# A change to a kernel

A Trainium2 kernel in raw Bass. Each change is traced through the code before it is run; then its result is given, and at the end why.

## The inputs

From the reference program:

~~~python
kernel_name = 'mk_xattn_seq_d1_seqx_r8_e6c2ed'
_drawn_inputs = setup_inputs
def setup_inputs(seed: int=0):
    np.random.seed(seed)
    _w = jnp.asarray
    def _rec_inputs():
        import jax
        import jax.numpy as jnp
        _rk = jax.random.key(seed)
        x = -0.0002928 + 1 * jax.random.normal(jax.random.fold_in(_rk, 1), (16, 100, 128), jnp.float32)
        _lenS = 100 - jax.random.randint(jax.random.fold_in(_rk, 7), (16,), 0, max(1, 100 // 4) + 1, jnp.int32)
        _lenS2 = 1444 - jax.random.randint(jax.random.fold_in(_rk, 8), (16,), 0, max(1, 1444 // 4) + 1, jnp.int32)
        _ctx_1024P = jax.random.normal(jax.random.fold_in(_rk, 11), (16, 16, 128), jnp.float32)
        _ctx_1024c = jax.random.dirichlet(jax.random.fold_in(_rk, 511), 0.3 * jnp.ones((16,), jnp.float32), (16, 1444))
        _ctx_1024t = jnp.einsum('bsk,bkd->bsd', _ctx_1024c, _ctx_1024P)
        _ctx_1024t = _ctx_1024t * jax.lax.rsqrt(jnp.mean(jnp.square(_ctx_1024t)) + 1e-12) * 0.953939
        ctx_1024 = -1.39393e-06 + 0.999914 * (_ctx_1024t + 0.3 * jax.random.normal(jax.random.fold_in(_rk, 611), (16, 1444, 128), jnp.float32))
        return (x, ctx_1024)
    x, ctx_1024 = _rec_inputs()
    def _L0_xattn_setup():
        import jax, jax.numpy as jnp
        import numpy as np
        B, L, D_E = (2, 256, 128)
        H, D_Q = (16, 64)
        EPS = 1e-05
        key = jax.random.key(seed)
        ks = jax.random.split(key, 12)
        s_in = 1.0 / np.sqrt(D_E)
        s_mid = 1.0 / np.sqrt(H * D_Q)
        return {'pre_q': jax.random.normal(ks[0], (B, L, D_E), jnp.float32), 'pre_k': jax.random.normal(ks[1], (B, L, D_E), jnp.float32), 'Wq': jax.random.normal(ks[2], (D_E, H * D_Q), jnp.float32) * s_in, 'bq': jnp.zeros((H * D_Q,), jnp.float32), 'Wk': jax.random.normal(ks[3], (D_E, H * D_Q), jnp.float32) * s_in, 'bk': jnp.zeros((H * D_Q,), jnp.float32), 'Wv': jax.random.normal(ks[4], (D_E, H * D_Q), jnp.float32) * s_in, 'bv': jnp.zeros((H * D_Q,), jnp.float32), 'Wo': jax.random.normal(ks[5], (H * D_Q, D_E), jnp.float32) * s_mid, 'bo': jnp.zeros((D_E,), jnp.float32), 'gamma': jnp.ones((D_E,), jnp.float32), 'beta': jnp.zeros((D_E,), jnp.float32)}
    _L0_xattn_all = _L0_xattn_setup()
    _L0_xattn_in = {k: v for k, v in _L0_xattn_all.items() if k in ('Wq', 'bq', 'Wk', 'bk', 'Wv', 'bv', 'Wo', 'bo', 'gamma', 'beta')}
    del _L0_xattn_all
    return {'x': x, 'ctx_1024': ctx_1024, 'L0_xattn_Wq': _L0_xattn_in['Wq'], 'L0_xattn_bq': _L0_xattn_in['bq'], 'L0_xattn_Wk': _L0_xattn_in['Wk'], 'L0_xattn_bk': _L0_xattn_in['bk'], 'L0_xattn_Wv': _L0_xattn_in['Wv'], 'L0_xattn_bv': _L0_xattn_in['bv'], 'L0_xattn_Wo': _L0_xattn_in['Wo'], 'L0_xattn_bo': _L0_xattn_in['bo'], 'L0_xattn_gamma': _L0_xattn_in['gamma'], 'L0_xattn_beta': _L0_xattn_in['beta']}
def setup_inputs(seed=0):
    import zlib
    import numpy as np
    out = dict(_drawn_inputs(seed))
    spreads = {'L0_xattn_bq': (0.0, 0.417),
     'L0_xattn_bk': (0.0, 0.8),
     'L0_xattn_bv': (0.0, 0.1),
     'L0_xattn_bo': (0.0, 0.1),
     'L0_xattn_gamma': (1.0, 0.2),
     'L0_xattn_beta': (0.0, 0.1)}
    factors = {}
    for name, (base, spread) in spreads.items():
        noise = np.random.default_rng([zlib.crc32(name.encode()), seed]).standard_normal(out[name].shape)
        drawn = base * np.exp(spread * noise) if base else spread * noise
        out[name] = jnp.asarray(drawn.astype(out[name].dtype))
    for name, factor in factors.items():
        out[name] = (out[name] * factor).astype(out[name].dtype)
    return out
~~~

## The kernel

This version passes the check below. Parts that the changes do not touch are left out, as marked.

~~~python
from contextlib import ExitStack
import concourse.bass as bass
from concourse import mybir
ALU = mybir.AluOpType
ACT = mybir.ActivationFunctionType
AX = mybir.AxisListType
F32 = mybir.dt.float32
F16 = mybir.dt.float16
P = 128
HEAD_DIM = 64
EPS = 1e-5
C_RANGE = 2.0 ** 5
# ... lines 13 to 16 left out
def cross_attention_kernel(nc, x, ctx_in, Wq, bq, Wk, bk, Wv, bv, Wo, bo, gamma, beta, out):
    B, QL, D = x.shape
    KL = ctx_in.shape[1]
    H = Wq.shape[1] // HEAD_DIM
    D_H = H * HEAD_DIM
    PAIRS = H // 2
    ROWS = H * QL
    KT = -(-KL // P)
    KTAIL = KL - (KT - 1) * P
    assert 3 * KTAIL <= P and B % 2 == 0
    WHOLE, HALF = divmod(ROWS, P)
    assert HALF == P // 2
    IN_PAIR = 2 * WHOLE + 1
    MIXED = WHOLE
    SEGS = WHOLE + 1
    N = IN_PAIR * (B // 2)
# ... lines 33 to 39 stand in the diff
    HG = 4
    NG = H // HG
    XG = 4
    NX = B // XG
    RING = 8
    P32S = 2
    UNSCALES = 4
    SCALE = float(HEAD_DIM) ** -0.5
    G_AT = 1
# ... lines 49 to 69 left out
    def segments_before(n):
        pair, i = divmod(n, IN_PAIR)
        return 2 * SEGS * pair + i + (1 if i > MIXED else 0)
    def window(n):
        pair, i = divmod(n, IN_PAIR)
        return (2 * pair, i) if i < MIXED else (2 * pair + 1, i - MIXED)
    def halves(n):
        return 16 * (n // 2 + 1)
    with ExitStack() as es:
        def sb(name, shape, dt=F32):
            return es.enter_context(nc.sbuf_tensor(name, shape, dt))
        def sem(name):
            return es.enter_context(nc.semaphore(name))
# ... lines 83 to 90 stand in the diff
        ct_lo = sb("ct_lo", [P, 2, KT * P], F16)
        c_raw = sb("c_raw", [P, 2, KT, D])
        ident = sb("ident", [P, P])
        early_sb = sb("early_sb", [P, 4, PAIRS, P])
        w_t = [early_sb[:, i] for i in range(3)]
        bv_wide = early_sb[:, 3]
        a16 = early_sb[:, 0:2].rearrange("p i c e -> p (i c e)").bitcast(F16).rearrange(
            "p (h i d) -> p h i d", i=2, d=P)
        x16 = early_sb[:, 2:4].rearrange("p i c e -> p (i c e)").bitcast(F16)[:, 0:2 * B * QL].rearrange(
# ... lines 100 to 102 left out
        ax_parts = sb("ax_parts", [P, 2, NG])
        ax_max = sb("ax_max", [P, 2])
        ax_top = sb("ax_top", [P, 2])
        ax_un = sb("ax_un", [P, 2])
        ax_scale = sb("ax_scale", [P, 2])
        g_un = sb("g_un", [P, 1])
        rows_sb = sb("rows_sb", [1, 3, P])
        ones_row = sb("ones_row", [1, P])
        table = sb("table", [P, 1])
        x_sb = sb("x_sb", [QL, B, D])
        xT = sb("xT", [P, B, QL])
        a_sb = sb("a_sb", [P, H, P])
        m_sb = sb("m_sb", [P, H, P])
        gb_sb = sb("gb_sb", [P, H])
        gb_b = sb("gb_b", [P, 2, H])
        g_un_b = sb("g_un_b", [P, 2])
# ... lines 119 to 125 stand in the diff
        g_raw = sb("g_raw", [P, H, QL])
        g_hi = sb("g_hi", [P, 2, ROWS], F16)
        g_lo = sb("g_lo", [P, 2, ROWS], F16)
        p32 = sb("p32", [P, P32S, SCOREW])
        bq_pairs = sb("bq_pairs", [P, PAIRS, 2])
        nmax = sb("nmax", [P, RING])
        psums = sb("psums", [P, RING])
        rsum = sb("rsum", [P, RING])
        rinv = sb("rinv", [P, RING])
# ... lines 135 to 137 left out
        z = sb("z", [QL, 2, D])
# ... lines 139 to 143 left out
        zn = sb("zn", [QL, 2, D])
        zg = sb("zg", [QL, 2, D])
        y = sb("y", [QL, 2, D])
        ps = es.enter_context(nc.psum_tensor("ps", [P, 8, 512], F32))
        O_BANK, JOB_BANK = 6, 7
# ... lines 149 to 155 left out
        s_top = sem("context_max_spread")
        s_axt = sem("ax_max_spread")
        s_ctop = sem("context_max_on_every_partition")
# ... lines 159 to 175 left out
        s_axa = sem("ax_max")
        s_axu = sem("ax_unscale_ready")
        s_axs = sem("ax_scale_ready")
        s_16h = sem("ax_hi_ready")
        s_16s = sem("ax_scaled")
        s_16 = sem("ax_split")
# ... lines 182 to 187 left out
        s_cs = sem("context_scaled")
        s_cl = sem("context_lo_ready")
# ... lines 190 to 205 left out
        s_th = [sem(f"p_hi_transposed{i}") for i in range(2)]
        s_tl = [sem(f"p_lo_transposed{i}") for i in range(2)]
        s_pv = sem("pv_ready")
        s_ot = sem("o_t_ready")
        s_fin = sem("output_projected")
        s_z = sem("residual_added")
        s_st = sem("stats_ready")
        s_ag = sem("mean_var_ready")
        s_vp = sem("var_plus_eps_ready")
        s_rd = sem("rstd_ready")
        s_zn = sem("normed_ready")
        s_zg = sem("gamma_applied")
        s_y = sem("y_ready")
# ... lines 219 to 239 stand in the diff
        def context_landed(b):
            return 16 * LOADS * (b // 2 + 1)
        def emptied(eng, k):
            if k in BY_VECTOR:
                eng.wait_ge(s_evd, BY_VECTOR.index(k) + 1)
            else:
                eng.wait_ge(s_eva, BY_SCALAR.index(k) + 1)
        def split(bank, n, w):
            return bank[:, 0:n * w].rearrange("p (n w) -> p n w", w=w)
        block = es.enter_context(nc.Block())
        @block.sync
        def _(sp):
            def load_context(b, g):
                a, e = TG * g, min(TG * g + TG, KT - 1)
                par = b % 2
                whole = ctx_in[b:b + 1, a * P:e * P, :].rearrange("o (t p) d -> p (o t) d", p=P)
                sp.dma_start(c_raw[:, par, a:e, :], whole).then_inc(s_c[par], 16)
                if g == NT - 1:
                    tail = ctx_in[b:b + 1, (KT - 1) * P:KL, :].rearrange("o p d -> p o d")
                    for i in range(3):
                        sp.dma_start(c_raw[i * KTAIL:(i + 1) * KTAIL, par, KT - 1:KT, :], tail).then_inc(s_c[par], 16)
            for half in range(2):
                cols = slice(half * D_H // 2, (half + 1) * D_H // 2)
                sp.dma_start(w_raw[0][:, cols], Wq[:, cols]).then_inc(s_w[0][half], 16)
            sp.wait_ge(s_zero, 1)
            for g in range(NT):
                load_context(0, g)
            sp.dma_start(x_sb[:, 0:XG, :], x[0:XG, :, :].rearrange("b q d -> q b d")).then_inc(s_x[0], 16)
            for half in range(2):
                cols = slice(half * D_H // 2, (half + 1) * D_H // 2)
                sp.dma_start(w_raw[2][:, cols], Wv[:, cols]).then_inc(s_w[2][half], 16)
            for g in range(NT):
                load_context(1, g)
            sp.dma_start(x_sb[:, XG:B, :], x[XG:B, :, :].rearrange("b q d -> q b d")).then_inc(s_x[1], 16)
            def transpose_context_hi(b):
                par = b % 2
                sp.wait_ge(s_chi, NT * (b + 1))
                if b > 1:
                    sp.wait_ge(s_sc, last_tile(b - 2) + 1)
                sp.dma_start_transpose(ct_hi[:, par, :].rearrange("p (t k) -> p t k", k=P),
                                       c_hi[:, par, :, :].rearrange("p t d -> p (t d)")).then_inc(s_cth[par], 16)
            def transpose_context_lo(b):
                par = b % 2
                if b == 0:
                    sp.wait_ge(s_clf, NT)
                else:
                    sp.wait_ge(s_cl, NT * b)
                if b > 1:
                    sp.wait_ge(s_sc, last_tile(b - 2) + 1)
                sp.dma_start_transpose(ct_lo[:, par, :].rearrange("p (t k) -> p t k", k=P),
                                       c_lo[:, par, :, :].rearrange("p t d -> p (t d)")).then_inc(s_ctl[par], 16)
# ... lines 291 to 306 stand in the diff
            transpose_context_hi(0)
            transpose_context_lo(0)
            for n in range(N + 1):
                if n >= 1:
                    transpose_lo(n - 1)
                if n == N:
                    break
                transpose_hi(n)
                w, r = window(n)
                if LOAD_AT <= r < LOAD_AT + NT and w + 2 < B:
                    if r == LOAD_AT:
                        sp.wait_ge(s_chl, w + 1)
                    load_context(w + 2, r - LOAD_AT)
                if r == CT_HI_AT and w + 1 < B:
                    transpose_context_hi(w + 1)
                if r == CT_LO_AT and w + 1 < B:
                    transpose_context_lo(w + 1)
                if r == STORE_AT and w >= 2:
                    store(w - 2)
            store(B - 2)
            store(B - 1)
            for par in range(2):
                sp.wait_ge(s_out[par], 16 * (B // 2))
# ... lines 330 to 340 stand in the diff
            def project_queries(bank, b, g):
                for c in range(HG):
                    mm = pe.matmul(bank[:, c * QL:(c + 1) * QL], a_sb[:, HG * g + c, :], xT[:, b, :],
                                   start=True, stop=True)
                return mm
            def project_queries_16(bank, b, g):
                for c in range(HG):
                    for a_part, x_part in ((0, 0), (1, 0), (0, 1)):
                        mm = pe.matmul(bank[:, c * QL:(c + 1) * QL], a16[:, HG * g + c, a_part, :], x16[:, b, x_part, :],
                                       start=(a_part + x_part == 0), stop=(x_part == 1))
                return mm
            def project_out(bank, par, heads):
                for h in heads:
                    mm = pe.matmul(bank[0:QL, 0:P], o_t[:, par, h * QL:(h + 1) * QL], m_sb[:, h, :],
                                   start=(h == 0), stop=(h == H - 1), skip_group_check=True)
                return mm
            def transpose_weights(i, half, k):
                bank = take(k)
                pe.wait_ge(s_w[i][half], 16)
                for c in range(4):
                    col = (4 * half + c) * P
                    mm = pe.transpose(bank[:, c * P:(c + 1) * P], w_raw[i][:, col:col + P], ident[:, :])
                mm.then_inc(s_fill, 1)
            def transpose_x(g, k):
                bank = take(k)
                pe.wait_ge(s_x[0 if g == 0 else 1], 16)
                for c in range(XG):
                    mm = pe.transpose(bank[:, c * QL:(c + 1) * QL], x_sb[:, XG * g + c, :], ident[0:QL, 0:QL])
                return mm
            def head_products_by_two(lhs, rhs, g, k):
                even, odd = take(k), take(k + 1)
                for c in range(HG):
                    h = 2 * HG * (g // 2) + 2 * c
# ... lines 374 to 379 left out
            def head_products(lhs, rhs, g, k):
                bank = take(k)
                for c, h in enumerate(range(H)[every_other(g)]):
                    mm = pe.matmul(bank[:, c * P:(c + 1) * P], lhs[half_rows(h), h // 2, :],
                                   rhs[half_rows(h), h // 2, :], start=True, stop=True)
                mm.then_inc(s_fill, 1)
            def query_bias(bank):
                pe.wait_ge(s_bq, 32)
                for c in range(PAIRS):
                    mm = pe.matmul(bank[:, XG * QL + 2 * c:XG * QL + 2 * c + 2], w_t[1][:, c, :], bq_pairs[:, c, :],
                                   start=True, stop=True)
                return mm
            def spread(column):
                return column.to_broadcast([P, P])
            def spread_context_max(bank, b):
                pe.wait_ge(s_cm, b + 1)
                pe.matmul(bank[:, 0:P], spread(c_max[:, NT:NT + 1]), ident[:, :], start=True, stop=True).then_inc(s_top, 1)
# ... lines 397 to 403 stand in the diff
                pe.transpose(ps[:, JOB_BANK, 0:P], ident[:, :], ident[:, :])
            for half in range(2):
                for i in range(2):
                    transpose_weights(i, half, 2 * half + i)
            for k in range(4):
                emptied(pe, k)
            head_products_by_two(w_t[0], w_t[1], 0, J_A)
            query_bias(take(J_X))
            head_products_by_two(w_t[0], w_t[1], 2, J_A + 2)
            transpose_x(0, J_X).then_inc(s_fill, 1)
            spread_context_max(job_bank(J_G + 2), 0)
            for k in (J_A, J_A + 1, J_X):
                emptied(pe, k)
            for g in range(NG):
                if g == 2:
                    emptied(pe, J_A + 2)
                    emptied(pe, J_A + 3)
                    pe.wait_ge(s_ctop, 1)
                project_queries(take(J_G + g), 0, g).then_inc(s_fill, 1)
# ... lines 423 to 433 left out
            def once(k):
                if k in (J_V0, J_V1):
                    transpose_weights(2, 0 if k == J_V0 else 1, k)
                elif k in J_M:
                    if k == J_M0:
                        emptied(pe, J_V0)
                        emptied(pe, J_V1)
                        pe.wait_ge(s_wo, 16)
                    head_products(w_t[2], wo_sb, J_M.index(k), k)
                elif k == J_R:
                    pe.wait_ge(s_gv, 2 * NG)
                    bias_rows(k)
                else:
                    transpose_x(1 + (J_X1, J_X2, J_X3).index(k), k).then_inc(s_fill, 1)
            def scores(n):
                bank = 3 * (n % 2)
                for b, row, rows, at in segments(n):
                    if n == first_tile(b):
                        pe.wait_ge(s_cth[b % 2], 16 * (b // 2 + 1))
                    g = (row + rows - 1) // (HG * QL)
                    if b == 0 and g == 0:
                        pe.wait_ge(s_gf, 1)
                    elif row == 0 or g > (row - 1) // (HG * QL):
                        pe.wait_ge(s_gs, NG * b + g)
# ... lines 458 to 461 left out
                for part in range(3):
                    for k in range(3):
                        a, e = KEYW * k, min(KEYW * k + KEYW, KL)
                        for b, row, rows, at in segments(n):
                            if part == 2 and k == 0 and n == first_tile(b):
                                pe.wait_ge(s_ctl[b % 2], 16 * (b // 2 + 1))
                            g = (g_hi, g_lo, g_hi)[part][:, b % 2, row:row + rows]
                            ct = (ct_hi, ct_hi, ct_lo)[part][:, b % 2, a:e]
                            mm = pe.matmul(ps[at:at + rows, bank + k, 0:e - a], g, ct, start=(part == 0), stop=(part == 2))
                mm.then_inc(s_sc, 1)
            def weigh(n):
                par = n % 2
                for i, (b, row, rows, at) in enumerate(segments(n)):
                    out_t = ps[:, O_BANK, at:at + rows]
                    if n > 0:
                        pe.wait_ge(s_ot, segments_before(n))
                    if n == first_tile(b):
                        pe.wait_ge(s_chl, b + 1)
# ... lines 480 to 491 stand in the diff
                bank = ps[:, JOB_BANK, :]
                for k in ONCE.get(n, ()):
                    once(k)
# ... lines 495 to 516 stand in the diff
                    if g == 0:
                        if w == 1:
                            emptied(pe, J_R)
                            for k in J_M:
                                emptied(pe, k)
                        if b < B:
                            pe.wait_ge(s_gv, NG * b)
                        else:
                            pe.wait_ge(s_z, B - 2)
                        pe.wait_ge(s_ot, SEGS * w)
                    mm = project_out(bank, (w - 1) % 2, range(HG * g, HG * (g + 1)))
                    if g == NG - 1:
                        mm.then_inc(s_fin, 1)
                if r == TOP_AT and w + 2 < B:
# ... lines 531 to 537 stand in the diff
            for n in range(N + LAG):
                if n < N:
                    if n == 0:
                        for k in (J_X, J_G, J_G + 1):
                            emptied(pe, k)
                    if n == 1:
                        for k in (J_A + 1, J_G + 2, J_G + 3):
# ... lines 545 to 551 stand in the diff
                    job(n)
                else:
                    if n == N:
                        pe.wait_ge(s_z, B - 1)
                    pe.wait_ge(s_ot, segments_before(n - LAG))
                    project_out(ps[:, JOB_BANK, :], (B - 1) % 2, range(heads_in(n - LAG - 1) if n > N else 0, heads_in(n - LAG)))
            pe.wait_ge(s_ot, SEGS * B)
            project_out(ps[:, JOB_BANK, :], (B - 1) % 2, range(heads_in(N - 1), H)).then_inc(s_fin, 1)
        def empty_prologue(eng, k, s_done, copy, scaled):
            eng.wait_ge(s_fill, k + 1)
            bank = job_bank(k)
            if k < J_A:
                last = copy(w_t[k % 2][:, 4 * (k // 2):4 * (k // 2) + 4, :], split(bank, 4, P))
            elif k < J_X:
                last = scaled(a_sb[:, every_other(k - J_A), :], split(bank, HG, P), SCALE)
            elif k == J_X:
                last = copy(xT[:, 0:XG, :], split(bank, XG, QL))
            elif k in (J_V0, J_V1):
                half = 0 if k == J_V0 else 4
                last = copy(w_t[2][:, half:half + 4, :], split(bank, 4, P))
            elif k == J_R:
                last = copy(rows_b[:, :, :], split(bank, 3, P))
            elif k in J_M:
                last = scaled(m_sb[:, every_other(J_M.index(k)), :], split(bank, HG, P), 1.0 / P_RANGE)
            else:
                g = 1 + (J_X1, J_X2, J_X3).index(k)
                last = copy(xT[:, XG * g:XG * g + XG, :], split(bank, XG, QL))
            last.then_inc(s_done, 1)
        def query_columns(g):
            return slice(HG * QL * g, HG * QL * (g + 1))
        def query_group(g):
            return g_raw[:, HG * g:HG * g + HG, :].rearrange("p h q -> p (h q)")
        @block.vector
        def _(dve):
            scaled = lambda o, i, by: dve.tensor_scalar(o, i, by, None, ALU.mult)
# ... lines 587 to 590 left out
            dve.memset(p_lo[:, :, KL + 2 * KTAIL:KT * P], 0.0)
            dve.memset(ax_parts[:, :, :], 0.0).then_inc(s_axz, 1)
            dve.memset(ones_row[:, :], 1.0).then_inc(s_const, 1)
            def context_max(b, g):
# ... lines 595 to 598 left out
                dve.tensor_reduce(c_max[:, g:g + 1], c_raw[:, b % 2, TG * g:TG * g + TG, :].rearrange("p t d -> p (t d)"),
                                  AX.X, ALU.max, apply_absolute_value=True).then_inc(s_am, 1)
                if g == NT - 1:
                    dve.wait_ge(s_am, NT * b + NT)
                    dve.tensor_reduce(c_max[:, NT:NT + 1], c_max[:, 0:NT], AX.X, ALU.max).then_inc(s_cm, 1)
            def context_scale(b, bank):
                dve.wait_ge(s_top, b + 1)
                dve.tensor_reduce(c_top[:, :], bank[:, 0:P], AX.X, ALU.max).then_inc(s_ctop, 1)
                dve.wait_ge(s_ctop, b + 1)
# ... lines 608 to 612 left out
                dve.tensor_scalar(un, c_top[:, :], C_LEAST, 1.0 / C_RANGE, ALU.max, ALU.mult).then_inc(s_us, 1)
                dve.wait_ge(s_us, b + 1)
                dve.reciprocal(alpha[:, b % 2:b % 2 + 1], un).then_inc(s_al, 1)
            def copy_queries(b, g, bank):
                heads = slice(HG * g, HG * g + HG)
                by = unscale[:, b % UNSCALES:b % UNSCALES + 1] if b < 3 else g_un_b[:, b % 2:b % 2 + 1]
                return dve.scalar_tensor_tensor(
                    out=g_raw[:, heads, :], in0=split(bank, HG, QL), scalar=by,
                    in1=gb_b[:, b % 2, heads].unsqueeze(2).to_broadcast([P, HG, QL]), op0=ALU.mult, op1=ALU.add)
            empty(0)
            empty(2)
            empty(J_A)
            for g in range(NT):
                context_max(0, g)
            context_scale(0, job_bank(J_G + 2))
            for g in range(NT):
                tiles = slice(TG * g, TG * g + TG)
                dve.wait_ge(s_chi, g + 1)
                dve.scalar_tensor_tensor(out=c_lo[:, 0, tiles, :].rearrange("p t d -> p (t d)"),
                                         in0=c_raw[:, 0, tiles, :].rearrange("p t d -> p (t d)"), scalar=alpha[:, 0:1],
                                         in1=c_hi[:, 0, tiles, :].rearrange("p t d -> p (t d)"),
                                         op0=ALU.mult, op1=ALU.subtract).then_inc(s_clf, 1)
            dve.wait_ge(s_gsc, 1)
            for g in range(NG):
                dve.wait_ge(s_fill, J_G + g + 1)
                copy_queries(0, g, job_bank(J_G + g)).then_inc(s_evd, 1)
                if g == 1:
                    dve.memset(ps[:, 2, LASTW:KEYW], NEVER).then_inc(s_never, 1)
# ... lines 641 to 643 left out
            emptied(dve, J_A + 1)
            dve.memset(ps[:, 5, LASTW:KEYW], NEVER).then_inc(s_never, 1)
            def parts_max(g):
                if g < NG:
                    data, result = a_sb[:, HG * g:HG * g + HG, :], ax_parts[:, 0, g:g + 1]
                    if g == 0:
                        for k in range(J_A, J_A + 4):
                            emptied(dve, k)
                else:
                    data, result = x_sb[:, XG * (g - NG):XG * (g - NG) + XG, :], ax_parts[0:QL, 1, g - NG:g - NG + 1]
                    dve.wait_ge(s_x[1], 16)
                dve.wait_ge(s_axz, 1)
                dve.tensor_reduce(result, data.rearrange("p i d -> p (i d)"), AX.X, ALU.max,
                                  apply_absolute_value=True).then_inc(s_ax, 1)
                if g == 2 * NG - 1:
                    dve.wait_ge(s_ax, 2 * NG)
# ... lines 660 to 666 stand in the diff
                dve.tensor_tensor(g_un[:, :], ax_un[:, 0:1], ax_un[:, 1:2], ALU.mult).then_inc(s_axs, 1)
                dve.reciprocal(ax_scale[:, :], ax_un[:, :]).then_inc(s_axs, 1)
            def row_max(n):
                bank = 3 * (n % 2)
                dve.wait_ge(s_sc, n + 1)
                dve.tensor_reduce(nmax[:, n % RING:n % RING + 1], ps[:, bank:bank + 3, 0:KEYW], AX.XY, ALU.max,
                                  negate=True).then_inc(s_nm, 1)
            def row_inverse(n):
                i = n % RING
                dve.wait_ge(s_exp, n + 1)
                dve.tensor_scalar(rsum[:, i:i + 1], psums[:, i:i + 1], 1.0 / P_RANGE, None, ALU.mult).then_inc(s_rs, 1)
                dve.wait_ge(s_rs, n + 1)
                dve.reciprocal(rinv[:, i:i + 1], rsum[:, i:i + 1]).then_inc(s_ri, 1)
            def lo_part(n):
                par, i = n % 2, n % RING
                dve.wait_ge(s_hi, n + 1)
                if n > 1:
                    dve.wait_ge(s_tl[par], halves(n - 2))
                dve.scalar_tensor_tensor(out=p_lo[:, par, 0:KL], in0=p32[:, n % P32S, 0:KL], scalar=rinv[:, i:i + 1],
                                         in1=p_hi[:, par, 0:KL], op0=ALU.mult, op1=ALU.subtract).then_inc(s_lo, 1)
            def take_queries(b, g):
                dve.wait_ge(s_gj, NG * (b - 1) + g + 1)
                dve.wait_ge(s_gsc, b + 1)
                dve.wait_ge(s_gs, NG * (b - 1) + g)
                copy_queries(b, g, ps[:, JOB_BANK, :]).then_inc(s_gv, 1)
            def take_rows(b):
# ... lines 693 to 697 left out
                dve.tensor_tensor(z[:, par, :], ps[0:QL, JOB_BANK, 0:D], x_sb[:, b, :], ALU.add).then_inc(s_z, 1)
# ... lines 699 to 702 left out
            def norm_rows(b):
                par = b % 2
                dve.wait_ge(s_rd, b + 1)
                dve.tensor_scalar(zn[:, par, :], z[:, par, :], mv[:, par, 0:1], rstd[:, par:par + 1], ALU.subtract,
                                  ALU.mult).then_inc(s_zn, 1)
            for n in range(N + 1):
                if n < N:
# ... lines 710 to 712 left out
                if n == N:
# ... lines 714 to 718 left out
                for k in ONCE.get(n, ()):
                    if k in BY_VECTOR:
                        empty(k)
                if n < NT:
                    context_max(1, n)
                elif n == FIRST_TOP:
                    context_scale(1, ps[:, JOB_BANK, :])
                if CMAX_AT <= r < CMAX_AT + NT and w + 2 < B:
                    context_max(w + 2, r - CMAX_AT)
                g = r - (G_AT if w else G_AT_FIRST)
                if 0 <= g < NG and w + 1 < B:
# ... lines 730 to 741 stand in the diff
        def _(act):
            for half in range(2):
                cols = slice(half * D_H // 2, (half + 1) * D_H // 2)
                act.dma_start(w_raw[1][:, cols], Wk[:, cols]).then_inc(s_w[1][half], 16)
            act.wait_ge(s_bqz, 1)
            for i in range(2):
                rows = slice(HEAD_DIM * i, HEAD_DIM * i + HEAD_DIM)
                act.dma_start(bq_pairs[rows, :, i:i + 1], bq.rearrange("(c i p o) -> i p c o", i=2, p=HEAD_DIM, o=1)[i],
                              allow_slow_non_contiguous=True).then_inc(s_bq, 16)
            act.wait_ge(s_ident, 1)
            act.activation(table[:, :], ident[:, 0:1], ACT.Exp)
# ... lines 753 to 755 left out
            def context_hi(b, g):
                if g == 0:
                    act.wait_ge(s_al, b + 1)
                    if b > 1:
                        act.wait_ge(s_pv, SEGS * (b - 1))
                tiles = slice(TG * g, TG * g + TG)
                act.activation(c_hi[:, b % 2, tiles, :], c_raw[:, b % 2, tiles, :], ACT.Copy,
                               scale=alpha[:, b % 2:b % 2 + 1]).then_inc(s_chi, 1)
            for k in (1, 3, J_A + 1, J_A + 2, J_A + 3, J_X):
                empty(k)
            act.activation(gb_sb[:, :], job_bank(J_X)[:, XG * QL:XG * QL + H], ACT.Copy, scale=SCALE).then_inc(s_gb, 1)
            for g in range(NT):
                context_hi(0, g)
            for g in range(NG):
                emptied(act, J_G + g)
                act.copy(g_hi[:, 0, query_columns(g)], query_group(g)).then_inc(s_part, 1)
            def exponentials(n):
# ... lines 773 to 777 left out
                act.activation(p32[:, n % P32S, :].rearrange("p (k w) -> p k w", w=KEYW), ps[:, bank:bank + 3, 0:KEYW],
                               ACT.Exp, bias=nmax[:, i:i + 1], accum_out=psums[:, i:i + 1]).then_inc(s_exp, 1)
            def hi_part(n):
                par, i = n % 2, n % RING
                act.wait_ge(s_ri, n + 1)
                if n > 1:
                    act.wait_ge(s_th[par], halves(n - 2))
                act.activation(p_hi[:, par, 0:KL], p32[:, n % P32S, 0:KL], ACT.Copy, scale=rinv[:, i:i + 1]).then_inc(s_hi, 1)
            def hi_tail(n):
                par, i = n % 2, n % RING
                if n > 1:
                    act.wait_ge(s_tl[par], halves(n - 2))
                tail = p32[:, n % P32S, (KT - 1) * P:KL].unsqueeze(1).to_broadcast([P, 2, KTAIL])
                act.activation(p_lo[:, par, KL:KL + 2 * KTAIL].rearrange("p (i k) -> p i k", i=2), tail, ACT.Copy,
                               scale=rinv[:, i:i + 1]).then_inc(s_pt, 1)
            def take_result(n):
                for i, (b, row, rows, at) in enumerate(segments(n)):
                    act.wait_ge(s_pv, segments_before(n) + len(segments(n)))
                    if row == 0 and b > 1:
                        act.wait_ge(s_fin, b - 1)
                    act.activation(o_t[:, b % 2, row:row + rows], ps[:, O_BANK, at:at + rows], ACT.Copy,
                                   scale=unscale[:, b % UNSCALES:b % UNSCALES + 1]).then_inc(s_ot, 1)
            for n in range(N + LAG):
                if n < N:
# ... lines 802 to 812 stand in the diff
                for k in ONCE.get(n, ()):
                    if k in BY_SCALAR:
                        empty(k)
                if A16_AT <= n < A16_AT + NG:
                    g = n - A16_AT
                    act.wait_ge(s_axs, 2)
                    act.activation(a16[:, HG * g:HG * g + HG, 0, :], a_sb[:, HG * g:HG * g + HG, :], ACT.Copy,
                                   scale=ax_scale[:, 0:1]).then_inc(s_16h, 1)
                elif X16_AT <= n < X16_AT + NX:
                    g = n - X16_AT
                    if g == 0:
                        for k in range(J_V0, N_PRO):
                            emptied(act, k)
                    act.activation(x16[:, XG * g:XG * g + XG, 0, :], xT[:, XG * g:XG * g + XG, :], ACT.Copy,
                                   scale=ax_scale[:, 1:2]).then_inc(s_16h, 1)
        @block.gpsimd
        def _(pool):
            pool.memset(ident[:, :], 0.0).then_inc(s_id0, 1)
            pool.wait_ge(s_id0, 1)
            pool.affine_select(out=ident[:, :], in_=ident[:, :], compare_op=ALU.not_equal, fill=1.0, base=0,
                               pattern=[[-1, P]], channel_multiplier=1).then_inc(s_ident, 1)
            pool.memset(c_raw[:, :, KT - 1, :], 0.0).then_inc(s_zero, 1)
# ... lines 835 to 839 left out
            def query_scales(b):
                un = unscale[:, b % UNSCALES:b % UNSCALES + 1]
                pool.wait_ge(s_al, b + 1)
                if b > 1:
                    pool.wait_ge(s_gv, NG * (b - 2))
                if b > 2:
                    pool.wait_ge(s_axs, 2)
                    pool.tensor_scalar(g_un_b[:, b % 2:b % 2 + 1], g_un[:, :], un, 1.0, ALU.mult, ALU.mult)
                pool.tensor_scalar(gb_b[:, b % 2, :], gb_sb[:, :], un, 1.0, ALU.mult, ALU.mult).then_inc(s_gsc, 1)
            def split_queries(b, g):
                par, cols = b % 2, query_columns(g)
                pool.wait_ge(s_gv, NG * (b - 1) + g + 1)
# ... lines 852 to 854 left out
                pool.wait_ge(s_part, NG * b + g + 1)
                pool.tensor_tensor(g_lo[:, par, cols], query_group(g), g_hi[:, par, cols], ALU.subtract).then_inc(s_gs, 1)
            def context_tail(b):
                par = b % 2
                if b > 1:
                    pool.wait_ge(s_pv, SEGS * (b - 1))
                pool.tensor_copy(c_tail[:, par, :], c_lo[:, par, KT - 1, :]).then_inc(s_tail, 1)
                pool.wait_ge(s_tail, b + 1)
                pool.tensor_copy(c_tail[0:2 * KTAIL, par, :], c_hi[0:2 * KTAIL, par, KT - 1, :]).then_inc(s_chl, 1)
# ... lines 864 to 877 stand in the diff
            def inverse_deviation(b):
                par = b % 2
                pool.wait_ge(s_ag, b + 1)
                pool.tensor_scalar(vpe[:, par:par + 1], mv[:, par, 1:2], EPS, None, ALU.add).then_inc(s_vp, 1)
                pool.wait_ge(s_vp, b + 1)
                pool.tensor_tensor(rstd[:, par:par + 1], vpe[:, par:par + 1], mhalf[:, :], ALU.pow).then_inc(s_rd, 1)
            def scale_rows(b):
                par = b % 2
                pool.wait_ge(s_zn, b + 1)
                pool.tensor_tensor(zg[:, par, :], zn[:, par, :], rows_b[0:QL, 1, :], ALU.mult).then_inc(s_zg, 1)
# ... lines 888 to 891 left out
            def leave_lo(i, raw, parts, scale):
                n, w = raw.shape[1], raw.shape[2]
                at = c_scaled[:, 0:n * w].rearrange("p (n w) -> p n w", w=w)
                if i:
                    pool.wait_ge(s_16, i)
                pool.tensor_scalar(at, raw, scale, 1.0, ALU.mult, ALU.mult).then_inc(s_16s, 1)
                pool.wait_ge(s_16s, i + 1)
                pool.tensor_tensor(parts[:, :, 1, :], at, parts[:, :, 0, :], ALU.subtract).then_inc(s_16, 1)
            pool.wait_ge(s_gb, 1)
            query_scales(0)
            for g in range(1, NG):
# ... lines 903 to 905 left out
            pool.wait_ge(s_clf, NT)
            context_tail(0)
            pool.wait_ge(s_bvl, 16)
            pool.tensor_copy(bv_wide[:, :, :],
                             bv_sb[:, :].unsqueeze(2).to_broadcast([P, PAIRS, P])).then_inc(s_bvw, 1)
            for w in range(B):
                b = w + 1
                if b < B:
                    query_scales(b)
# ... lines 915 to 925 stand in the diff
                        emptied(pool, J_X3)
# ... lines 927 to 937 stand in the diff
            inverse_deviation(B - 1)
            scale_rows(B - 1)
_INS = ['x', 'ctx_1024', 'L0_xattn_Wq', 'L0_xattn_bq', 'L0_xattn_Wk', 'L0_xattn_bk', 'L0_xattn_Wv', 'L0_xattn_bv',
        'L0_xattn_Wo', 'L0_xattn_bo', 'L0_xattn_gamma', 'L0_xattn_beta']
_OUTS = [((16, 100, 128), 'float32')]
def kernel(**inputs):
    import numpy as _np
    import concourse.bacc as _bacc
# ... lines 946 to 960 left out
~~~

## The check

Each version is built for the chip and then run in the instruction-level simulator with its race detector on. The run must end, and the outputs must be finite and agree with the reference within bounds. A version can fail by a data race, a semaphore race, a deadlock, NaN or inf, wrong values, a read of memory that it has not written, or a refusal by the build. The simulator fills memory that was never written with NaN and refuses most reads of bytes that still belong to an earlier tile. The race detector takes semaphore waits and drains, with what follows from them, as order. Queue order serves between TensorE's matmuls and transposes, except in the row-tile case below; on another engine it does not order a compute instruction's write after an earlier compute instruction's read, whatever the distance. It also counts as data races, when nothing orders them, two engines on one PSUM bank and 32-partition quadrant, reads included; two matmuls from different row tiles of one tiling mode into one bank and quadrant; and two Pool instructions in which different Q7 cores both read or both write the same 16 partitions, the cores being counted from each operand's start partition. A wait on an engine's compute instruction covers its earlier compute instructions. Most reads of SBUF or PSUM bytes last written under another tensor's name are refused, padding included.

## Change 1, to the kernel above

~~~diff
--- before.py
+++ after.py
@@ -33,7 +33,8 @@
     KEYW = 482
     LASTW = KL - 2 * KEYW
     SCOREW = 3 * KEYW
-    LAG = 3
+    LAG = 4
+    PTS = 3
     LOADS = 6
     TG = 4
     NT = KT // TG
@@ -83,8 +84,8 @@
         sb("pad_to_256_bytes", [P, 32])
         p_hi = sb("p_hi", [P, 2, KT * P], F16)
         p_lo = sb("p_lo", [P, 2, KT * P], F16)
-        pt_hi = sb("pt_hi", [P, 2, KT - 1, P], F16)
-        pt_lo = sb("pt_lo", [P, 2, KT, P], F16)
+        pt_hi = sb("pt_hi", [P, PTS, KT - 1, P], F16)
+        pt_lo = sb("pt_lo", [P, PTS, KT, P], F16)
         c_hi = sb("c_hi", [P, 2, KT, D], F16)
         c_lo = sb("c_lo", [P, 2, KT, D], F16)
         ct_hi = sb("ct_hi", [P, 2, KT * P], F16)
@@ -119,7 +120,7 @@
         rows_b = sb("rows_b", [P, 3, P])
         c_tail = sb("c_tail", [P, 2, D], F16)
         c_max = sb("c_max", [P, NT + 1])
-        c_scaled = sb("c_scaled", [P, KT * D])
+        c_scaled = sb("c_scaled", [P, TG * D])
         c_top = sb("c_top", [P, 1])
         alpha = sb("alpha", [P, 2])
         unscale = sb("unscale", [P, UNSCALES])
@@ -219,21 +220,22 @@
         s_out = [sem(f"stored{i}") for i in range(2)]
         J_A, J_X = 4, 8
         J_G = 9
-        J_V0, J_X1, J_V1, J_X2, J_M0, J_X3 = range(J_G + NG, J_G + NG + 6)
-        J_M1, J_M2, J_M3, J_R = range(J_X3 + 1, J_X3 + 5)
+        J_V0, J_X1, J_V1, J_X2, J_X3 = range(J_G + NG, J_G + NG + 5)
+        J_M0, J_M1, J_M2, J_M3, J_R = range(J_X3 + 1, J_X3 + 6)
         N_PRO = J_R + 1
         J_M = (J_M0, J_M1, J_M2, J_M3)
-        BY_SCALAR = [1, 3, J_A + 1, J_A + 2, J_A + 3, J_X, J_V0, J_X1, J_V1, J_M0, J_M1, J_M3]
+        BY_SCALAR = [1, 3, J_A + 1, J_A + 2, J_A + 3, J_X, J_V0, J_X1, J_V1, J_M1, J_M3]
         BY_VECTOR = [k for k in range(N_PRO) if k not in BY_SCALAR]
-        ONCE = {0: (J_V0, J_X1), 1: (J_V1, J_X2), 2: (J_M0, J_X3), 8: (J_M1,), 9: (J_M2,), 10: (J_M3,), 17: (J_R,)}
+        ONCE = {0: (J_V0, J_X1), 1: (J_V1, J_X2), 2: (J_X3,),
+                8: (J_M0,), 9: (J_M1,), 10: (J_M2,), 12: (J_M3,), 17: (J_R,)}
         FIRST_TOP = 3
         PARTS_AT = 3
-        AX_AT = 12
-        A16_AT = 13
+        AX_AT = 11
+        A16_AT = 12
         X16_AT = 18
         WARM_UP = 12
         def job_bank(k):
-            return ps[:, k % 8 if k < J_V0 else O_BANK if k in (J_V0, J_V1, J_M0) else JOB_BANK, :]
+            return ps[:, k % 8 if k < J_V0 else O_BANK if k in (J_V0, J_V1) else JOB_BANK, :]
         def every_other(g):
             first = g // 2 * 2 * HG + g % 2
             return slice(first, first + 2 * HG - 1, 2)
@@ -291,16 +293,16 @@
             def transpose_hi(n):
                 par = n % 2
                 sp.wait_ge(s_hi, n + 1)
-                if n > 1:
-                    sp.wait_ge(s_pv, segments_before(n - 1))
-                sp.dma_start_transpose(pt_hi[:, par, :, :], p_hi[:, par, 0:(KT - 1) * P]).then_inc(s_th[par], 16)
+                if n >= PTS:
+                    sp.wait_ge(s_pv, segments_before(n - PTS + 1))
+                sp.dma_start_transpose(pt_hi[:, n % PTS, :, :], p_hi[:, par, 0:(KT - 1) * P]).then_inc(s_th[par], 16)
             def transpose_lo(n):
                 par = n % 2
                 sp.wait_ge(s_lo, n + 1)
                 sp.wait_ge(s_pt, n + 1)
-                if n > 1:
-                    sp.wait_ge(s_pv, segments_before(n - 1))
-                sp.dma_start_transpose(pt_lo[:, par, :, :], p_lo[:, par, :]).then_inc(s_tl[par], 16)
+                if n >= PTS:
+                    sp.wait_ge(s_pv, segments_before(n - PTS + 1))
+                sp.dma_start_transpose(pt_lo[:, n % PTS, :, :], p_lo[:, par, :]).then_inc(s_tl[par], 16)
             def store(b):
                 sp.wait_ge(s_y, b + 1)
                 sp.dma_start(out[b, :, :], y[:, b % 2, :]).then_inc(s_out[b % 2], 16)
@@ -330,11 +332,13 @@
         @block.tensor
         def _(pe):
             def take(k):
-                if k == J_M1:
+                if k == J_M0:
                     pe.wait_ge(s_gv, NG)
+                elif k == J_M3:
+                    pe.wait_ge(s_axa, 1)
                 elif k >= 8:
-                    emptied(pe, {J_V0: J_A + 2, J_X1: J_A + 3, J_V1: J_V0, J_X2: J_X1, J_M0: J_V1, J_X3: J_X2,
-                                 J_M2: J_M1, J_M3: J_M2, J_R: J_M3}.get(k, k - 8))
+                    emptied(pe, {J_V0: J_A + 2, J_X1: J_A + 3, J_V1: J_V0, J_X2: J_X1, J_X3: J_X2,
+                                 J_M1: J_M0, J_M2: J_M1, J_R: J_M3}.get(k, k - 8))
                 return job_bank(k)
             def half_rows(h):
                 return slice(HEAD_DIM * (h % 2), HEAD_DIM * (h % 2) + HEAD_DIM)
@@ -397,7 +401,7 @@
             def spread_ax_max(bank):
                 pe.wait_ge(s_axc, 1)
                 for i in range(2):
-                    mm = pe.matmul(bank[:, i * P:(i + 1) * P], spread(ax_max[:, i:i + 1]), ident[:, :], start=True, stop=True)
+                    mm = pe.matmul(bank[:, (1 + i) * P:(2 + i) * P], spread(ax_max[:, i:i + 1]), ident[:, :], start=True, stop=True)
                 mm.then_inc(s_axt, 1)
             pe.wait_ge(s_ident, 1)
             for _ in range(WARM_UP):
@@ -480,12 +484,12 @@
                     pe.wait_ge(s_th[par], halves(n))
                     for t in range(KT - 1):
                         for c in (c_hi, c_lo):
-                            pe.matmul(out_t, c[:, b % 2, t, :], pt_hi[:, par, t, at:at + rows],
+                            pe.matmul(out_t, c[:, b % 2, t, :], pt_hi[:, n % PTS, t, at:at + rows],
                                       start=(t == 0 and c is c_hi), stop=False)
                     pe.wait_ge(s_tl[par], halves(n))
                     for t in range(KT):
                         c = c_hi[:, b % 2, t, :] if t < KT - 1 else c_tail[:, b % 2, :]
-                        mm = pe.matmul(out_t, c, pt_lo[:, par, t, at:at + rows], start=False, stop=(t == KT - 1))
+                        mm = pe.matmul(out_t, c, pt_lo[:, n % PTS, t, at:at + rows], start=False, stop=(t == KT - 1))
                     mm.then_inc(s_pv, 1)
             def job(n):
                 w, r = window(n)
@@ -495,22 +499,19 @@
                 if n == FIRST_TOP:
                     emptied(pe, J_X3)
                     spread_context_max(bank, 1)
-                if n == AX_AT:
-                    pe.wait_ge(s_ctop, 3)
-                    spread_ax_max(bank)
                 b, g = w + 1, r - (G_AT if w else G_AT_FIRST)
                 if 0 <= g < NG and b < B:
                     if g > 0:
                         pe.wait_ge(s_gv, NG * (b - 1) + g)
                     elif b == 2:
-                        pe.wait_ge(s_axu, 1)
+                        emptied(pe, J_M3)
                     else:
                         pe.wait_ge(s_ctop, b + 1)
                     if b < 3:
                         project_queries(bank, b, g).then_inc(s_gj, 1)
                     else:
                         if b == 3 and g == 0:
-                            pe.wait_ge(s_16, 4)
+                            pe.wait_ge(s_16, NG + NX)
                         project_queries_16(bank, b, g).then_inc(s_gj, 1)
                 g = r - FIN_AT
                 if 0 <= g < NG and w > 0:
@@ -531,7 +532,9 @@
                     if w > 0:
                         pe.wait_ge(s_z, w)
                     else:
-                        emptied(pe, J_M3)
+                        emptied(pe, J_M2)
+                    if n == AX_AT:
+                        spread_ax_max(bank)
                     spread_context_max(bank, w + 2)
             def heads_in(n):
                 return (HALF + P * (n - first_tile(B - 1) - 1)) // QL
@@ -545,7 +548,7 @@
                             emptied(pe, k)
                     scores(n)
                 if n == LAG:
-                    emptied(pe, J_M0)
+                    emptied(pe, J_V1)
                 if n >= LAG:
                     weigh(n - LAG)
                 if n < N:
@@ -660,7 +663,7 @@
                     dve.tensor_reduce(ax_max[:, :], ax_parts[:, :, :], AX.X, ALU.max).then_inc(s_axc, 1)
             def parts_scale():
                 dve.wait_ge(s_axt, 1)
-                dve.tensor_reduce(ax_top[:, :], split(ps[:, JOB_BANK, :], 2, P), AX.X, ALU.max).then_inc(s_axa, 1)
+                dve.tensor_reduce(ax_top[:, :], split(ps[:, JOB_BANK, P:], 2, P), AX.X, ALU.max).then_inc(s_axa, 1)
                 dve.wait_ge(s_axa, 1)
                 dve.tensor_scalar(ax_un[:, :], ax_top[:, :], C_LEAST, 1.0 / AX_RANGE, ALU.max, ALU.mult).then_inc(s_axu, 1)
                 dve.wait_ge(s_axu, 1)
@@ -730,12 +733,12 @@
                     take_queries(w + 1, g)
                 if PARTS_AT <= n < PARTS_AT + 2 * NG:
                     parts_max(n - PARTS_AT)
-                elif n == AX_AT:
-                    parts_scale()
                 if r == TOP_AT and w > 0:
                     norm_rows(w - 1)
                 if r == TOP_AT and w + 2 < B:
                     context_scale(w + 2, ps[:, JOB_BANK, :])
+                if n == AX_AT:
+                    parts_scale()
             take_rows(B - 1)
             norm_rows(B - 1)
         @block.scalar
@@ -802,11 +805,10 @@
                     exponentials(n)
                 if n >= LAG:
                     take_result(n - LAG)
-                if 1 <= n <= N:
-                    hi_tail(n - 1)
                 if n >= N:
                     continue
                 hi_part(n)
+                hi_tail(n)
                 w, r = window(n)
                 if CHI_AT <= r < CHI_AT + NT and w + 1 < B:
                     context_hi(w + 1, r - CHI_AT)
@@ -864,14 +866,15 @@
             def context_lo(b):
                 par = b % 2
                 pool.wait_ge(s_al, b + 1)
-                pool.tensor_scalar(c_scaled[:, :], c_raw[:, par, :, :].rearrange("p t d -> p (t d)"),
-                                   alpha[:, par:par + 1], 1.0, ALU.mult, ALU.mult).then_inc(s_cs, 1)
-                pool.wait_ge(s_cs, b)
                 for g in range(NT):
                     tiles = slice(TG * g, TG * g + TG)
+                    if NT * b + g > NT:
+                        pool.wait_ge(s_cl, NT * (b - 1) + g)
+                    pool.tensor_scalar(c_scaled[:, :], c_raw[:, par, tiles, :].rearrange("p t d -> p (t d)"),
+                                       alpha[:, par:par + 1], 1.0, ALU.mult, ALU.mult).then_inc(s_cs, 1)
+                    pool.wait_ge(s_cs, NT * (b - 1) + g + 1)
                     pool.wait_ge(s_chi, NT * b + g + 1)
-                    pool.tensor_tensor(c_lo[:, par, tiles, :].rearrange("p t d -> p (t d)"),
-                                       c_scaled[:, TG * D * g:TG * D * (g + 1)],
+                    pool.tensor_tensor(c_lo[:, par, tiles, :].rearrange("p t d -> p (t d)"), c_scaled[:, :],
                                        c_hi[:, par, tiles, :].rearrange("p t d -> p (t d)"), ALU.subtract).then_inc(s_cl, 1)
                 pool.wait_ge(s_cl, NT * b)
                 context_tail(b)
@@ -915,11 +918,11 @@
                     for g in range(NG):
                         split_queries(b, g)
                     if w == 1:
-                        pool.wait_ge(s_16h, NG)
-                        for i in range(2):
-                            heads = slice(i * H // 2, (i + 1) * H // 2)
-                            leave_lo(i, a_sb[:, heads, :], a16[:, heads], ax_scale[:, 0:1])
-                        pool.wait_ge(s_16, 2)
+                        for g in range(NG):
+                            pool.wait_ge(s_16h, g + 1)
+                            heads = slice(HG * g, HG * g + HG)
+                            leave_lo(g, a_sb[:, heads, :], a16[:, heads], ax_scale[:, 0:1])
+                        pool.wait_ge(s_16, NG)
                     context_lo(b)
                     if w == 1:
                         emptied(pool, J_R)
@@ -927,11 +930,11 @@
                         pool.wait_ge(s_ax, 2 * NG)
                         pool.tensor_tensor(x_sb[:, :, :], x_sb[:, :, :], rows_b[0:QL, 0:1, :].to_broadcast([QL, B, D]),
                                            ALU.add).then_inc(s_xres, 1)
-                        pool.wait_ge(s_16h, NG + NX)
-                        for i in range(2):
-                            batches = slice(i * B // 2, (i + 1) * B // 2)
-                            leave_lo(2 + i, xT[:, batches, :], x16[:, batches], ax_scale[:, 1:2])
-                        pool.wait_ge(s_16, 4)
+                        for g in range(NX):
+                            pool.wait_ge(s_16h, NG + g + 1)
+                            batches = slice(XG * g, XG * g + XG)
+                            leave_lo(NG + g, xT[:, batches, :], x16[:, batches], ax_scale[:, 1:2])
+                        pool.wait_ge(s_16, NG + NX)
                 if w > 0:
                     inverse_deviation(w - 1)
                     scale_rows(w - 1)
~~~

### Trace

1. Hunks in order.
- Constants: LAG 3→4, new PTS=3.
- pt_hi and pt_lo get PTS slots. c_scaled shrinks to TG*D.
- Job numbers: J_X3 now precedes J_M0. J_M0 moves to JOB_BANK and to vector. ONCE, AX_AT (11) and A16_AT (12) change.
- SP transposes: slot n % PTS, wait on s_pv changed.
- take(): J_M0 waits s_gv, J_M3 waits s_axa.
- spread_ax_max writes columns 128 to 383 and moves under TOP_AT.
- weigh reads slot n % PTS.
- job(): b == 2 waits on J_M3, s_16 waits for 8, TOP waits on J_M2. In PE's main loop n == LAG waits on J_V1.
- DVE parts_scale moves after context_scale.
- ACT hi_tail(n) runs in iteration n.
- Pool context_lo works per group; leave_lo runs in eight pieces.

2. Sizes. KL=1444, KT=12, KTAIL=36, ROWS=1600, IN_PAIR=25, SEGS=13, N=200, NT=3, NG=NX=4. Per partition pt_hi adds 11·128·2=2816 bytes, pt_lo 3072, and c_scaled gives back 4096. Growth is 1792 bytes, and pt_hi stays a multiple of 256 bytes (8448). The total cannot be formed.

3. Does a pt slot get overwritten too soon? transpose_hi(3) writes slot 0 after `sp.wait_ge(s_pv, segments_before(n - PTS + 1))`, that is segments_before(1)=1, so weigh(0) has finished. At n=14 the value is segments_before(12)=12, which covers tiles 0 to 11, hence tile 11, the slot's last user. At n=199 it covers tile 196. transpose_lo carries the same values.

4. Can s_th or s_tl now mix two DMAs, since tile n-2 need not be weighed when tile n is issued? The semaphore is still by parity. transpose_hi(n) waits s_hi n+1, and hi_part(n) first does `act.wait_ge(s_th[par], halves(n - 2))`. So the n-2 DMA has all 16 increments before the n DMA starts. For lo, lo_part(n) waits s_tl halves(n-2) before s_lo. Each semaphore has one DMA in flight, which meets the Trainium skill's DMA page on sharing a semaphore.

5. Does LAG=4 with three slots deadlock? transpose_hi(n) needs weigh(n-3), in PE iteration n+1 after scores(n+1). Its inputs th and tl of n-3 are issued by SP iteration n-2. weigh(n-3) needs take_result(n-4), which ACT does in iteration n before hi_part(n). ACT's take_result(n-4) needs weigh(n-4) in PE iteration n. hi_part(n) needs hi(n-2), which needs weigh(n-5) in PE iteration n-1. All arrows go backwards.

6. hi_tail(n) now needs tl halves(n-2) in iteration n. transpose_lo(n-2) is in SP iteration n-1 and needs s_lo n-1, s_pt n-1 (ACT iteration n-2) and weigh(n-5). No cycle. Its rinv and p32 inputs are covered by `act.wait_ge(s_ri, n + 1)` in hi_part(n), just ahead. Tile 199 is reached since n<N runs to 199. The p32 rewrite by exponentials(n) depends on waits in left-out lines; hi_tail(n-2) is now issued earlier than before, so any s_pt wait there is only easier to meet.

7. ACT context_hi(2) waits s_pv 13, met by weigh(12) in PE iteration 16. That needs take_result(11), in ACT iteration 15, so CHI_AT must be at least 3. CHI_AT is left out. No printed line makes it smaller, and alpha for batch 1 comes only from DVE iteration 3 (`FIRST_TOP = 3`), which makes a smaller value unlikely.

8. Job counters. J_V0..J_R are 13,14,15,16,17,18,19,20,21,22. PE fill order by ONCE: V0, X1, V1, X2, X3, M0, M1, M2, M3, R, the same order, so `s_fill >= k+1` holds. BY_VECTOR ends 16,17,18,20,22, emptied at n=1,2,8,10,17. BY_SCALAR ends 13,14,15,19,21, emptied at n=0,0,1,9,12. Both lists match their engines' order.

9. Banks. O_BANK: J_V0, then J_V1 after J_V0 is emptied, then weigh(0) at n=4 after `emptied(pe, J_V1)`. JOB_BANK: X1, X2, X3 chained; FIRST_TOP waits on X3; queries of batch 1; J_M0 at n=8 waits s_gv 4; M1 waits on M0, M2 on M1; n=11 waits on M2.

10. Does spread_ax_max get issued? It stands under `if r == TOP_AT` with `n == AX_AT`; window(11) is (0, 11), so TOP_AT must be 11. That constant is left out. The old wait `s_ctop, 3` at n=12 puts TOP_AT at 11 or below, and the new ONCE skips 11. Should TOP_AT differ, DVE would hang on s_axt; the printed lines do not show that it does.

11. Data at n=11. parts_max runs n=3 to 10, so s_axc is set by DVE iteration 10. PE writes columns 128 to 383, then 0 to 127. DVE waits s_top 3, a later matmul than the ax ones, so the bank is quiet when context_scale reads it. parts_scale reads `ps[:, JOB_BANK, P:]`, split in two of 128: the same columns. J_M3 at n=12 waits s_axa, which follows both DVE reads. Each matmul is its own start/stop group, so clearing bits loses nothing.

12. At n=13 the batch 2 queries wait `emptied(pe, J_M3)`, which ACT reaches at n=12 once `s_fill` is 22. J_R at n=17 waits s_gv 8. m_sb is complete: project_out for w=1 waits on all J_M. a16 at n=12 overlays w_t[0:2], read only in the prologue; ACT's preceding s_fill 22 wait covers those reads. x16 at 18 waits on all jobs.

13. Pool. context_lo(1), g=0: 3>3 is false and c_scaled has no earlier user. g=1 waits s_cl 1, s_cs 2. Batch 2, g=0 waits s_cl 3; batch 15, g=2 waits s_cl 44, s_cs 45. All counts match one increment per group. The subtract's width is 512 on both sides. leave_lo uses 4·128=512 and 4·100=400 columns, inside c_scaled; pieces i=1..7 wait s_16 i, and context_lo's end wait on s_cl and the s_16 waits separate the users. s_16h g+1 follows ACT order, a16 first and then x16. PE waits s_16 8, the new total.

14. Tail. n=200: heads_in(196)=1088//100=10, with s_ot through tile 195. n=203: heads 13 to heads_in(199)=14. The last call does 14 and 15. Heads are contiguous from 0 to 15.

15. The riskiest new access is the three-slot pt rewrite with parity semaphores, closed by the s_pv wait in step 3 and hi_part's s_th wait in step 4. What remains is the hidden TOP_AT and CHI_AT; a wrong value there would be a hang. The forecast is a pass.

Verdict before the run: it passes the check (chance of passing: 87 in 100).

### Result

The version passed the check. It also gave the right result on a Trainium2 chip.

## Why change 1 passed

A near version failed with a data race:

~~~text
PsumBankConflict: PSUM bank conflict (core 0): DVE READ(ps) and the earlier PE WRITE(ps) both use PSUM bank 7, partitions 0-31, and nothing orders them: the earlier instruction is PE instruction #505 and engine DVE is only synchronized with PE instructions through #503.
Prior Instruction I-2295 :  PE Matmult out=[dt.float32@ps_set+3840:[[4096, 128], [1, 128]]] in=[dt.float32@ident_set:[[128, 128], [1, 128]], dt.float32@ax_max_set+1:[[2, 128], [0, 128]]] start_tensor_calc=True stop_tensor_calc=True tile_size=(128, 128) tile_position=(0, 0)  update:S[ax_max_spread]++1
[cut]
~~~

From that version to this one:

~~~diff
--- before.py
+++ after.py
@@ -534,7 +534,7 @@
                     else:
                         emptied(pe, J_M2)
-                    spread_context_max(bank, w + 2)
                     if n == AX_AT:
                         spread_ax_max(bank)
+                    spread_context_max(bank, w + 2)
             def heads_in(n):
                 return (HALF + P * (n - first_tile(B - 1) - 1)) // QL
~~~

The tightest place is PSUM bank 7 at `AX_AT`, where `spread_ax_max(bank)` and `spread_context_max(bank, w + 2)` both write it. On DVE, `context_scale(w + 2, ps[:, JOB_BANK, :])` reads the bank first, after a wait on `s_top` alone. `s_axt` is waited for only afterwards, in `parts_scale()`.

In this version the ax matmuls come first, so the matmul that increments `s_top` is the last PE write. A wait on an engine's compute instruction covers its earlier compute instructions, and DVE finds the bank quiet.

The near version issues the context matmul first. DVE is then synchronized only through #503, while #505, the second ax matmul, is unordered. Its update `ax_max_spread` and its output at +3840 (7·512 + 256, the columns of i = 1) identify it. The reader is likely `context_scale`'s reduce, since the message names no DVE instruction. Disjoint columns do not help: the check's rule, and the PSUM page of the Trainium skill, count bank and quadrant.

In the kernel before the change, the ax matmuls ran in a separate job after `pe.wait_ge(s_ctop, 3)`, so the context read was over before they wrote. The next writer, `J_M3`, waits for `s_axa`, which comes after both DVE reads.

The trace in hindsight. Step 11 decided it: it saw that `s_top` 3 comes from "a later matmul than the ax ones, so the bank is quiet", the very order that the near version reverses. Step 15 ranked the three-slot `pt_hi` and `pt_lo` rewrite as riskier; steps 3 and 4 close that with `s_pv` and `hi_part`'s `s_th` wait. Steps 7 and 10 rested on `CHI_AT` and `TOP_AT`, which are left out. The pass settles that neither value hangs the run, and that the uncounted space total of step 2 fits.

To carry over. When two matmul groups are merged into one PSUM bank and the reader waits for only one group's semaphore before its first read, check that this group is the last one issued; disjoint columns of the bank give no protection.
